# A change to a kernel

A Trainium2 kernel in raw Bass. Each change is traced through the code before it is run; then its result is given, and at the end why.

## The inputs

From the reference program:

~~~python
kernel_name = 'mk_xattn_ffn_d1_seqx_r4_2b2fab'
~~~

The reference program's inputs, by name, type and shape:

~~~text
x: float32 [16, 128, 256]
ctx_1024: float32 [16, 128, 256]
mask_Bx1x1xS2_ik0: int32 [16, 1, 1, 128]
mask_1x1xSxS2_ik0: int32 [1, 1, 128, 128]
L0_xattn_Wq: float32 [256, 256]
L0_xattn_bq: float32 [256]
L0_xattn_Wk: float32 [256, 256]
L0_xattn_bk: float32 [256]
L0_xattn_Wv: float32 [256, 256]
L0_xattn_bv: float32 [256]
L0_ffn_Ws1: float32 [256, 1024]
L0_ffn_bs1: float32 [1024]
L0_ffn_Ws2: float32 [512, 256]
L0_ffn_bs2: float32 [256]
L0_ffn_We1: float32 [12, 256, 1536]
L0_ffn_be1: float32 [12, 1536]
L0_ffn_We2: float32 [12, 768, 256]
L0_ffn_be2: float32 [12, 256]
L0_ffn_Wr: float32 [256, 12]
L0_ffn_br: float32 [12]
~~~

## The kernel

This version passes the check below. Parts that the changes do not touch are left out, as marked.

~~~python
import math
import concourse.bass as bass
from concourse import mybir
P = 128
B, S, D = 16, 128, 256
H, HD = 16, 16
N = B * S
PAIRS = B // 2
E = 12
HR, HS = 3 * D, 2 * D
KC = D // P
TAU = 1.5
EPS = 1e-5
FILL = -1e30
TILES = N // P
SLOTS = (2 * N + (P - 1) * E + (E - 2)) // P
# ... lines 17 to 23 left out
SHARED_ROW, V_ROW, K_ROW, Q_ROW = E, E + 1, E + 2, E + 3
# ... lines 25 to 37 left out
def build(nc, x_d, ctx_d, pad_d, sub_d, wq_d, wk_d, wv_d, bias_d, bst_d, tab_d, ws1_d, ws2_d, w1_d,
# ... lines 39 to 42 left out
    vec, act, pool, pe_ = nc.vector, nc.scalar, nc.gpsimd, nc.tensor
# ... lines 44 to 51 left out
    offset_of = {}
    def put(name, shape, dt, where=at):
        t = nc.alloc_sbuf_tensor_at(name, shape, dt, offset=where[0])
        offset_of[name] = where[0]
        where[0] += (size(shape, dt) + 31) // 32 * 32
        return t
    x_all = put("x_all", [P, TILES * D], f32)
    xn2_all = put("xn2_all", [P, TILES * D], f32)
    const = put("const", [P, C_ALL], f32)
    bias_tab = put("bias_tab", [P, D], f32r)
    sel_s = put("sel_s", [P, P], f32r)
# ... lines 63 to 101 left out
    pad_b = put("pad_b", [P, B * S], i32, own)
    mask_b = put("mask_b", [P, B, S], bf16, own)
    xn2p = put("xn2p", [P, 2, D], f32, own)
    c_raw = put("c_raw", [P, KC, 256], f32, own)
    ctx_next = put("ctx_next", [P, KC, 256], f32, [offset_of["xn2p"]])
    assert own[0] <= nc.sbuf_top, own[0] - nc.sbuf_top
    low = [ring_at]
    wqh = put("wqh", [P, KC, D], f32r, low)
    wql = put("wql", [P, KC, D], f32r, low)
    wkh = put("wkh", [P, KC, D], f32r, low)
    wkl = put("wkl", [P, KC, D], f32r, low)
    wvh = put("wvh", [P, KC, D], f32r, low)
    wvl = put("wvl", [P, KC, D], f32r, low)
    xTh1 = put("xTh1", [P, KC, 256], f32r, low)
    xTl1 = put("xTl1", [P, KC, 256], f32r, low)
    cTh = [put(f"cTh{i}", [P, KC, 256], f32r, low) for i in range(2)]
    cTl = [put(f"cTl{i}", [P, KC, 256], f32r, low) for i in range(2)]
    q_hi = [put(f"q_hi{i}", [P, 2, 256], f32r, low) for i in range(2)]
    q_lo = [put(f"q_lo{i}", [P, 2, 256], f32r, low) for i in range(2)]
    sel_k = put("sel_k", [P, 256], f32r, low)
    sel_q = put("sel_q", [P, 256], f32r, low)
    km_hi = [put(f"km_hi{i}", [P, 2, 2, 2, P], f32r, low) for i in range(2)]
# ... lines 124 to 130 stand in the diff
    upper = put("upper", [P, P], f32, xr)
    upper_b = put("upper_b", [P, P], bf16, xr)
    ones_b = put("ones_b", [P, P], bf16, xr)
    logits = put("logits", [P, TILES, E], f32, xr)
    assert xr[0] <= offset_of["xrow"] + size([P, 2, D], f32)
    fr = [ring_at + ((RING - 1) * SLOT_W + 2 * (W1S + W2S)) * 4]
    probT = put("probT", [P, 4, 4, P], f32, fr)
    prob.append(put("prob3", [P, 2, 4, P], f32, fr))
    assert fr[0] <= ring_at + RING * SLOT_W * 4
    wk1 = [work_at[0]]
    xn1 = put("xn1", [P, 2, D], f32, wk1)
    sub_b = put("sub_b", [P, S], i32, wk1)
    cut_s = put("cut_s", [P, S], f32, wk1)
    assert wk1[0] <= offset_of["hTh0"]
    lg = put("lg", [P, TILES, E], f32, [offset_of["xn1"]])
    yl = [offset_of["y_lo"]]
    att = put("att", [P, D], f32, yl)
    pro = [offset_of["stage1"]]
    wq_raw = put("wq_raw", [P, KC, D], f32, pro)
    wk_raw = put("wk_raw", [P, KC, D], f32, pro)
    wv_raw = put("wv_raw", [P, KC, D], f32, pro)
    pr2 = [offset_of["prob0"]]
    bias_raw = put("bias_raw", [P, D], f32, pr2)
    pr3 = [offset_of["xn2_all"]]
    bias_cut = put("bias_cut", [P, D], f32r, pr3)
    ub = [offset_of["pad_b"]]
    pb = [offset_of["pad_b"]]
# ... lines 158 to 170 left out
    ones_e = put("ones_e", [P, E], f32, [offset_of["rden"]])
# ... lines 172 to 175 left out
    rt = [offset_of["c_raw"] + size([P, KC, 256], f32)]
# ... lines 177 to 181 left out
    assert rt[0] <= offset_of["xgh"]
    rt = [offset_of["up_bias"] + BIAS_W * 4]
    eq = put("eq", [P, TILES, E], f32, rt)
    cnt_i = put("cnt_i", [P, E], i32, rt)
    cnt_s = put("cnt_s", [P, E], i32, rt)
    tiles_e = put("tiles_e", [P, E], f32, rt)
    cum_e = put("cum_e", [P, E], f32, rt)
    assert rt[0] <= offset_of["mask_b"]
    rt = [offset_of["mask_b"]]
    past = put("past", [P, 3, E - 1], f32, rt)
    assert rt[0] <= offset_of["up_bias"] + 2 * BIAS_W * 4
    ga = [ring_at + SLOT_W * 4]
    gath = put("gath", [P, TILES, 2, D], f32, ga)
    ident = const[:, C_ID:C_ID + P]
    ps_s = nc.alloc_psum_tensor("ps_s", [P, 4, 512], f32)
    ps_t = nc.alloc_psum_tensor("ps_t", [P, 2, 512], f32)
    ps_o = nc.alloc_psum_tensor("ps_o", [P, 512], f32)
    ps_x = nc.alloc_psum_tensor("ps_x", [P, 512], f32)
    step_bank = [ps_x[:, :], ps_t[:, 1, :]]
    sum_bank = [ps_t[:, 0, 0:D], ps_o[:, 0:D]]
    hid_bank = [ps_t[:, 0, 0:D], ps_t[:, 1, 0:D], ps_s[:, 3, 0:D]]
    def sem(name):
        return nc.alloc_semaphore(name)
# ... lines 205 to 210 stand in the diff
        "masks_ready", "wk_hi", "wq_hi", "wv_hi", "wk_lo", "wq_lo", "wv_lo"))
    bias_cut_done, bias_ready, cut_ready, c_hi, c_split = map(sem, (
        "bias_cut_done", "bias_ready", "cut_ready", "c_hi", "c_split"))
    scores_ready, shifted, maxed, exp_done, pt_ready, pt_copied, pv_done, normed = map(sem, (
        "scores_ready", "shifted", "maxed", "exp_done", "pt_ready", "pt_copied", "pv_done", "normed"))
    ot_copied, ot_ready = sem("ot_copied"), sem("ot_ready")
    added, idents_ready, setup_ready = sem("added"), sem("idents_ready"), sem("setup_ready")
    router_in, upper_in = sem("router_in"), sem("upper_in")
    v_ones = sem("v_ones")
    xb_ready, xb_hi, xb_free, ln1_var, ln1_rs, ln2_var, ln2_rs, xn1_ready, xn2_ready, xn2_saved = map(sem, (
        "xb_ready", "xb_hi", "xb_free", "ln1_var", "ln1_rs", "ln2_var", "ln2_rs", "xn1_ready",
        "xn2_ready", "xn2_saved"))
    vstep, nstep, ln1_bn, pstep, pstep2, pconv = map(sem, (
        "vstep", "nstep", "ln1_bn", "pstep", "pstep2", "pconv"))
    zero_ready = sem("zero_ready")
    chosen_ready, ranks_ready, tables_ready, rows_ready, scattered, ex_ready, gap_ready = map(sem, (
        "chosen_ready", "ranks_ready", "tables_ready", "rows_ready", "scattered", "ex_ready", "gap_ready"))
    out_rows_ready = sem("out_rows_ready")
    slots_ready, rows_spread = sem("slots_ready"), sem("rows_spread")
    weights_ready, wstep = sem("weights_ready"), sem("wstep")
    xt_ready, xt_hi, xt_lo = map(sem, ("xt_ready", "xt_hi", "xt_lo"))
    xrow_in = [sem("xrow_in0"), sem("xrow_in1")]
    y_out = [sem("y_out0"), sem("y_out1")]
    up_ready = [sem(f"up_ready{i}") for i in range(3)]
    up_copied = [sem(f"up_copied{i}") for i in range(3)]
    first_bias_in, up_bias_in = sem("first_bias_in"), sem("up_bias_in")
    gelu_done = [sem(f"gelu_done{i}") for i in range(3)]
    hid_done = [sem(f"hid_done{i}") for i in range(3)]
    ht_ready = [sem(f"ht_ready{i}") for i in range(3)]
    ht_hi = [sem(f"ht_hi{i}") for i in range(3)]
    ht_lo = [sem(f"ht_lo{i}") for i in range(3)]
    y_ready, y_done, shared_bias_in = map(sem, (
        "y_ready", "y_done", "shared_bias_in"))
    y_half = sem("y_half")
    xg_ready, xg_hi, xg_lo, chunk_up, gated, hidden, hidden_hi, hidden_lo, down_done, sums_ready, sums_done = map(sem, (
        "xg_ready", "xg_hi", "xg_lo", "chunk_up", "gated", "hidden", "hidden_hi", "hidden_lo",
        "down_done", "sums_ready", "sums_done"))
    raw1_in, raw2_in, conv_hi, converted = map(sem, ("raw1_in", "raw2_in", "conv_hi", "converted"))
    gathered = [sem(f"gathered{t}") for t in range(TILES)]
    combined, stored = sem("combined"), sem("stored")
# ... lines 251 to 259 left out
    def batch_in(p):
        return BATCH_OF.get(p) if isinstance(p, int) else None
    def order(p, first, last):
# ... lines 263 to 266 left out
        if isinstance(p, int) and p == 1:
            return ["k", "q", "v", "xT"]
        if isinstance(p, int) and p == PAIRS - 2:
            return ["r", "k", "q", "v", "l", "n", "R", "L"]
        return ["r", "k", "q", "v", "l", "xT"]
    def base_of(p, first):
        if first:
            return len(FIRST)
        if isinstance(p, int) and p in (1, PAIRS - 1):
            return len(FIRST) + 5 if p == 1 else base_of(PAIRS - 2, False) + 8
        return 6 * p + len(FIRST) - 3
    def index_of(s, p, first, last, again=False):
        todo = order(p, first, last)
        return base_of(p, first) + (todo.index(s, todo.index(s) + 1) if again else todo.index(s))
    def bank_of(s, p, first, last, again=False):
        return index_of(s, p if isinstance(p, int) else 0, first, last, again) % 2
# ... lines 283 to 305 left out
        return chunk(g - FRONT_G if g >= FRONT_G else g, c) % 3
    FILLS, FILL_ROWS = 8, REGIONS * REGION // (8 * P)
    LAST_R = base_of(PAIRS - 1, False)
    PAIR_STEPS_END = base_of(PAIRS - 1, False) + len(order(PAIRS - 1, False, True))
    block = nc.Block()
    with block:
        @block.sync
        def _(sp):
            def load_ctx(pp):
                sp.dma_start(c_raw[:, :, :], ctx_d[:, bass.ds(pp * 256, 256)].rearrange("(c p) n -> p c n", p=P))\
                    .then_inc(ctx_in, 16)
            load_ctx(0)
            sp.dma_start(x_all[:, 0:2 * D].rearrange("p (t d) -> p t d", d=D),
                         x_d[0:2 * P, :].rearrange("(t p) d -> p t d", p=P)).then_inc(x_in, 16)
            sp.dma_start(wq_raw[:, :, :], wq_d.rearrange("(c p) n -> p c n", p=P)).then_inc(wq_in, 16)
            sp.dma_start(const[:, P:], const_d[:, P:C_ALL]).then_inc(const_in, 16)
            sp.dma_start(sub_b[:, :], sub_d).then_inc(mask_in, 16)
            sp.dma_start(pad_b[:, 0:MASK_A * S], pad_d[0:MASK_A * S].partition_broadcast(P)).then_inc(mask_in, 16)
            sp.dma_start(wv_raw[:, :, :], wv_d.rearrange("(c p) n -> p c n", p=P)).then_inc(wv_in, 16)
            sp.dma_start(bias_raw[:, :], tab_d).then_inc(bias_in, 16)
            sp.dma_start(x_all[:, 2 * D:4 * D].rearrange("p (t d) -> p t d", d=D),
                         x_d[2 * P:4 * P, :].rearrange("(t p) d -> p t d", p=P)).then_inc(x_next_in, 16)
# ... lines 328 to 333 stand in the diff
            sp.dma_start(upper[:, :], const_d[:, C_UP:]).then_inc(upper_in, 16)
            sp.dma_start(wr[:, :, :], wr_d.rearrange("(c p) n -> p c n", p=P)).then_inc(router_in, 16)
            sp.dma_start(br[:, :], br_d.partition_broadcast(P)).then_inc(router_in, 16)
            sp.wait_ge(c_split, 1)
            load_ctx(2)
            sp.wait_ge(wk_lo, 1)
            sp.wait_ge(wq_lo, 1)
            sp.wait_ge(wv_lo, 1)
            sp.dma_start(stage1[:, 0:W1S].rearrange("p (c n) -> p c n", c=KC),
                         ws1_d.rearrange("(c p) n -> p c n", p=P)).then_inc(shared_in, 16)
            sp.dma_start(stage2[:, 0:W2S].rearrange("p (c n) -> p c n", n=D),
                         ws2_d.rearrange("(c p) n -> p c n", p=P)).then_inc(shared_in, 16)
            sp.dma_start(bst[:, :], bst_d).then_inc(shared_bias_in, 16)
            def fill(c):
                sp.dma_start(rows_in[bass.ds(c * FILL_ROWS * P, FILL_ROWS * P), :]
                             .rearrange("(p r) d -> p (r d)", p=P).rearrange("p (r n) -> p r n", n=2 * D),
                             y_row[:, :, :].rearrange("p (o t) d -> p o (t d)", o=1).broadcast_to([P, FILL_ROWS // 2, 2 * D]))\
                    .then_inc(zero_out, 16)
            sp.wait_ge(zero_ready, 1)
            fill(0)
            def save_xn2(q):
                sp.wait_ge(xn2_ready, q + 1)
# ... lines 356 to 372 left out
            sp.dma_start(rows_out[bass.ds((SLOTS - E) * P, E * P), :]
                         .rearrange("(p r) d -> p (r d)", p=P).rearrange("p (r n) -> p r n", n=2 * D),
                         y_row[:, :, :].rearrange("p (o t) d -> p o (t d)", o=1).broadcast_to([P, E // 2, 2 * D]))\
# ... lines 376 to 380 left out
            def load_slot(s, par):
                row = row_of(s)
                if not (isinstance(s, int) and s < 2):
                    sp.wait_ge(xt_ready, s - 1)
                sp.dma_start(xrow[:, par, :], rows_in[bass.ds(row, P), :]).then_inc(xrow_in[par], 16)
# ... lines 386 to 401 left out
            for t in range(TILES):
                sp.wait_ge(combined, 2 * (t + 1))
                sp.dma_start(out_d[t * P:(t + 1) * P, :], x_all[:, t * D:(t + 1) * D]).then_inc(stored, 16)
            sp.wait_ge(stored, 16 * TILES)
        @block.tensor
        def _(pe):
            def transposes(dst, src, n):
                for c in range(KC):
                    for b in range(n):
                        last = pe_.transpose(dst[:, (c * n + b) * P:(c * n + b + 1) * P],
                                             src[:, b, c * P:(c + 1) * P], ident)
                return last
            def step(s, pp, par, idx, bank, first=False, parts=(0, 1)):
                if not first and 0 in parts:
                    pe.wait_ge(xb_free, idx - 1)
                ps = first_bank[idx] if first else step_bank[bank]
                if s == "xT":
                    pe.wait_ge(xn1_ready, pp + 1)
                    last = transposes(ps, xn1, 2)
                elif s in "qk":
                    wh, wl = (wqh, wql) if s == "q" else (wkh, wkl)
                    hi, lo = (xTh1, xTl1) if s == "q" else (cTh[par], cTl[par])
                    if s == "k" and 0 in parts:
                        pe.wait_ge(c_split, pp + 1)
                    for r in parts:
                        cols = slice(r * P, (r + 1) * P)
                        n = 0
                        for w, t in ((wh, hi), (wh, lo), (wl, hi)):
                            for c in range(KC):
                                last = pe_.matmul(ps[:, r * 256:(r + 1) * 256], w[:, c, cols], t[:, c, :],
                                                  start=n == 0, stop=False)
                                n += 1
                        if s == "k" and first and r == 0:
                            pe.wait_ge(bias_ready, 1)
                        last = pe_.matmul(ps[:, r * 256:(r + 1) * 256], bias_tab[:, cols],
                                          sel_k[:, :] if s == "k" else sel_q[:, :], start=False, stop=True)
                else:
                    for b in parts:
# ... lines 440 to 450 stand in the diff
                if s == "r":
                    pe.wait_ge(xb_free, idx - 1)
                    pe.wait_ge(xn2_ready, q + 1)
                    last = transposes(step_bank[bank], xn2p, 2)
                else:
                    pe.wait_ge(xb_free, router_free)
                    for b in range(2):
                        for c in range(KC):
                            last = pe_.matmul(step_bank[bank][:, b * E:(b + 1) * E], xn2T[:, c, b * P:(b + 1) * P],
                                              wr[:, c, :], start=c == 0, stop=c == KC - 1)
                last.then_inc(xb_ready, 1)
            def ranks(ps, batch):
                t0, t1 = BATCHES[batch]
                out = ps[:, 0:(t1 - t0) * E]
                pe_.matmul(out, upper_b[:, :], chosen[:, t0:t1, :].rearrange("p t e -> p (t e)"), start=True, stop=False)
                if batch:
                    pe_.matmul(out.rearrange("p (t e) -> p t e", e=E), ones_b[:, :],
                               before_b[:, batch - 1:batch, :].broadcast_to([P, t1 - t0, E]), start=False, stop=False)
                for j in range(t0, t1 - 1):
                    k = t1 - 1 - j
                    last = pe_.matmul(out[:, (j + 1 - t0) * E:].rearrange("p (t e) -> p t e", e=E), ones_b[:, :],
                                      chosen[:, j:j + 1, :].broadcast_to([P, k, E]), start=False, stop=j == t1 - 2)
# ... lines 473 to 477 left out
            def scores(p, par, b):
                if not (isinstance(p, int) and p == 0 and b == 0):
                    pe.wait_ge(shifted, (p * 2 + b) * 2)
                for j in range(4):
                    pe_.matmul(ps_s[:, j, :].rearrange("p (g t) -> p g t", g=4), ident_b[:, :],
                               mask_b[:, bass.ds(p * 2 + b, 1), :].broadcast_to([P, 4, P]), start=True, stop=False)
                for r in range(2):
                    for n, (q, k) in enumerate(((q_hi, km_hi), (q_lo, km_hi), (q_hi, km_lo))):
                        for j in range(4):
                            rows = slice(32 * j, 32 * j + 32)
                            last = pe_.matmul(ps_s[:, j, r * 256:(r + 1) * 256].rearrange("p (a t) -> p a t", a=2),
# ... lines 489 to 491 left out
            def prob_transposes(batch, odd, g, bank=0, copied=0):
                pe.wait_ge(exp_done, batch * 2 + g // 2 + 1)
                if not (isinstance(batch, int) and batch == 0 and g == 0):
                    pe.wait_ge(pt_copied, batch * 4 + g - copied)
                for j in range(4):
                    last = pe_.transpose(ps_t[:, bank, j * P:(j + 1) * P], prob[2 * odd + g // 2][:, g % 2, j, :], ident)
                last.then_inc(pt_ready, 1)
            def values(b, par, batch, groups=(0, 1, 2, 3)):
                for g in groups:
                    pe.wait_ge(pt_copied, batch * 4 + g + 1)
                    if g == 0 and not (isinstance(batch, int) and batch == 0):
                        pe.wait_ge(normed, batch)
                    for j in range(4):
                        last = pe_.matmul(ps_o[32 * j:32 * j + VW, g * P:(g + 1) * P], v_sb[par][:, b, 4 * g + j, :],
                                          probT[:, g, j, :], start=True, stop=True)
                    last.then_inc(pv_done, 1)
            def out_transposes(batch):
                pe.wait_ge(ot_copied, batch + 1)
                for g in range(4):
                    last = pe_.transpose(ps_o[:, g * P:(g + 1) * P], outT[:, g * P:(g + 1) * P], ident)
                last.then_inc(ot_ready, 1)
            SPIN = 1
            def spin(n, out=ps_o[:, 0:D]):
                for _ in range(n):
                    pe_.matmul(out, y_row[:, 0, 0:P], y_row[:, 1, :], start=True, stop=True)
# ... lines 517 to 532 left out
            def x_group(g):
# ... lines 534 to 538 left out
                for c in range(KC):
                    for b in range(2):
                        a = (2 * g + b) * D + c * P
                        last = pe_.transpose(ps_x[:, (2 * c + b) * P:(2 * c + b + 1) * P], xn2_all[:, a:a + P], ident)
# ... lines 543 to 568 left out
                def put(s, parts=(0, 1), again=False):
                    if s not in todo:
                        return
                    idx, bank = index_of(s, p, first, last, again), bank_of(s, p, first, last, again)
                    if s == "n":
                        rank_step(idx, bank, batch_in(p))
                    elif s in ("r", "l"):
                        router(s, p - 2, idx, bank, index_of("v", p, first, last))
                    elif s in ("R", "L"):
                        router(s.lower(), p - 1, idx, bank, index_of("R", p, first, last) + 1)
                    else:
                        step(s, p + (2 if s == "xT" and (again or not first) else 1), 1 - par, idx, bank, parts=parts)
# ... lines 581 to 626 left out
            def chunk_ups(g, c, place):
# ... lines 628 to 636 left out
                for half in range(2):
                    n = 0
                    for off, x in ((0, xgh), (0, xgl), (W1S, xgh)):
                        for k in range(KC):
                            last = pe_.matmul(ps_s[:, c, half * D:(half + 1) * D],
# ... lines 642 to 645 left out
            def chunk_down(g, c, place):
# ... lines 647 to 654 left out
                for t in range(2):
                    out = sum_bank[t]
                    pe_.matmul(out, hTh[b][:, t, :], weights(place, a, D), start=c == 0, stop=False)
                    pe_.matmul(out, hTh[b][:, t, :], weights(place, a + D, D), start=False, stop=False)
                    last = pe_.matmul(out, hTl[b][:, t, :], weights(place, a, D), start=False, stop=False)
                last.then_inc(down_done, 1)
                if c == CHUNKS - 1:
                    for t in range(2):
                        last = pe_.matmul(sum_bank[t], sel_s[:, :], bias_tab[:, :],
                                          start=False, stop=True)
                    last.then_inc(sums_ready, 1)
            def up(s, i, place):
                if isinstance(s, int) and s == 0:
# ... lines 668 to 670 left out
                for x, off in ((xTh, 0), (xTh, W1R), (xTl, 0)):
                    for c in range(KC):
                        last = pe_.matmul(ps_s[:, i, :], x[:, c, :], weights(place, off + c * 2 * HR + i * 2 * D, 2 * D),
# ... lines 674 to 676 left out
            def hid_transposes(s, i):
                pe.wait_ge(hid_done[i], s + 1)
                for c in range(2):
                    last = pe_.transpose(hid_bank[i][:, c * P:(c + 1) * P], ag[i][:, 0, c * P:(c + 1) * P], ident)
                last.then_inc(ht_ready[i], 1)
            def x_slot(s, par, turn):
                pe.wait_ge(xrow_in[par], (turn + 1) * 16)
                if isinstance(s, int) and s == 0:
                    pe.wait_ge(xg_lo, FRONT_G)
                for c in range(KC):
                    last = pe_.transpose(ps_x[:, c * P:(c + 1) * P], xrow[:, par, c * P:(c + 1) * P], ident)
                last.then_inc(xt_ready, 1)
            def down(s, place):
                pe.wait_ge(ht_lo[PIECES - 1], s + 1)
                if not (isinstance(s, int) and s == 0):
                    pe.wait_ge(y_done, s)
                for i in range(PIECES):
                    for c in range(2):
                        a = 2 * W1R + (2 * i + c) * 2 * D
                        pe_.matmul(ps_o[:, :], hTh[i][:, c, :], weights(place, a, 2 * D), start=i == 0 and c == 0, stop=False)
                        last = pe_.matmul(ps_o[:, 0:D], hTl[i][:, c, :], weights(place, a, D), start=False,
                                          stop=i == PIECES - 1 and c == 1)
                last.then_inc(y_ready, 1)
            def last_ranks():
# ... lines 701 to 705 left out
                pe_.matmul(out, ones_b[:, :], before_b[:, len(BATCHES) - 2, :], start=True, stop=False)
                for j in range(t0, t1):
                    last = pe_.matmul(out, ones_b[:, :], chosen[:, j, :], start=False, stop=j == t1 - 1)
                last.then_inc(ranks_ready, 1)
            def slot_rows():
                pe.wait_ge(slots_ready, 1)
                for j in range(3):
                    last = pe_.matmul(ps_t[:, 1, j * SLOTS:(j + 1) * SLOTS], slot_col[:, j:j + 1].broadcast_to([P, P]),
# ... lines 714 to 821 left out
        def _(sc):
# ... lines 823 to 826 left out
            def step(s, par, idx, bank, first=False):
                ps = first_bank[idx] if first else step_bank[bank]
                sc.wait_ge(xb_ready, idx + 1)
                if s == "xT":
                    act.activation(xTh1[:, :, :], ps[:, :].rearrange("p (c n) -> p c n", c=KC),
                                   ACT.Identity).then_inc(xb_hi, 1)
                elif s == "q":
                    act.activation(q_hi[par][:, :, :], ps[:, :].rearrange("p (r n) -> p r n", r=2), ACT.Identity)\
                        .then_inc(xb_hi, 1)
                elif s == "k":
                    for a, col in ((0, C_EVEN), (1, C_ODD)):
                        last = act.activation(keys_of(km_hi[par], a), ps[:, :], ACT.Identity, scale=const[:, col:col + 1])
                    last.then_inc(xb_hi, 1)
                else:
                    sc.wait_ge(xb_free, idx)
                    act.activation(v_sb[par][:, :, :, 0:HD],
                                   ps[:, :].rearrange("p (b h d) -> p b h d", b=2, h=H), ACT.Identity)\
                        .then_inc(xb_free, 1)
            def prob_copy(batch, g, bank=0):
                sc.wait_ge(pt_ready, batch * 4 + g + 1)
                if not (isinstance(batch, int) and batch == 0):
# ... lines 848 to 857 left out
            def router(s, idx, bank):
                if s == "r":
                    ps = step_bank[bank]
                    sc.wait_ge(xb_ready, idx + 1)
                    sc.wait_ge(xb_free, idx)
                    act.activation(xn2T[:, :, :], ps[:, :].rearrange("p (c n) -> p c n", c=KC), ACT.Identity)\
# ... lines 864 to 899 left out
                def put(s, again=False):
                    if s not in todo:
                        return
                    idx, bank = index_of(s, p, first, last, again), bank_of(s, p, first, last, again)
                    if s in ("r", "R"):
                        router("r", idx, bank)
                    else:
                        step(s, 1 - par, idx, bank)
# ... lines 908 to 963 left out
            def hid_hi(s, i):
                sc.wait_ge(ht_ready[i], s + 1)
                if isinstance(s, int) and s == 0:
# ... lines 967 to 971 left out
            def x_hi(s):
                sc.wait_ge(xt_ready, s + 1)
                if not (isinstance(s, int) and s == 0):
# ... lines 975 to 1043 left out
        def _(ve):
            own_steps = [0]
            def chain(ins):
                own_steps[0] += 1
                ins.then_inc(vstep, 1)
                ve.wait_ge(vstep, own_steps[0])
            def ln1_stats(pp):
                for b in range(2):
                    vec.bn_stats(bn1[:, b, :], x_all[:, bass.ds((pp * 2 + b) * D, D)]).then_inc(ln1_bn, 1)
                ve.wait_ge(ln1_bn, pp * 2 + 2)
                if not (isinstance(pp, int) and pp == 0):
                    ve.wait_ge(xn1_ready, pp)
                vec.memset(tick[:, :], 0.0)
                for b in range(2):
                    last = vec.bn_aggr(mv1[:, b, :], bn1[:, b, :])
                last.then_inc(ln1_var, 1)
            vec.memset(half[:, :], -0.5)
            vec.memset(eps[:, :], EPS).then_inc(setup_ready, 1)
            vec.memset(euler[:, :], math.e)
            vec.memset(minus[:, :], -1.0)
            vec.memset(y_row[:, :], 0.0).then_inc(zero_ready, 1)
            for par in range(2):
                vec.memset(v_sb[par][:, :, :, HD + 1:VW], 0.0)
                vec.memset(v_sb[par][:, :, :, HD:HD + 1], 1.0).then_inc(v_ones, 1)
# ... lines 1068 to 1074 stand in the diff
                vec.tensor_scalar(bias_cut[:, :], bias_raw[:, :], const[0:P, C_LOB:C_LOB + 1], None, ALU.mult)\
                    .then_inc(bias_cut_done, 1)
                ve.wait_ge(bias_cut_done, 1)
                vec.tensor_tensor(bias_tab[:, :], bias_raw[:, :], bias_cut[:, :].bitcast(f32), ALU.subtract)\
                    .then_inc(bias_ready, 1)
            ve.wait_ge(x_in, 16)
            ln1_stats(0)
            ve.wait_ge(wk_hi, 1)
            vec.tensor_tensor(wkl[:, :, :], wk_raw[:, :, :], wkh[:, :, :].bitcast(f32), ALU.subtract).then_inc(wk_lo, 1)
            ve.wait_ge(wq_hi, 1)
            vec.tensor_tensor(wql[:, :, :], wq_raw[:, :, :], wqh[:, :, :].bitcast(f32), ALU.subtract).then_inc(wq_lo, 1)
            ve.wait_ge(ln1_rs, 1)
            for b in range(2):
                last = vec.tensor_scalar(xn1[:, b, :], x_all[:, b * D:(b + 1) * D], mv1[:, b, 0:1], rs1[:, b:b + 1],
                                         ALU.subtract, ALU.mult)
            last.then_inc(xn1_ready, 1)
            tables()
            def step(s, par, idx, hi_idx, bank, first=False):
                ps = first_bank[idx] if first else step_bank[bank]
                ve.wait_ge(xb_hi, hi_idx + 1)
                if s == "xT":
                    vec.tensor_tensor(xTl1[:, :, :], ps[:, :].rearrange("p (c n) -> p c n", c=KC),
                                      xTh1[:, :, :].bitcast(f32), ALU.subtract).then_inc(xb_free, 1)
                elif s == "q":
                    vec.tensor_tensor(q_lo[par][:, :, :], ps[:, :].rearrange("p (r n) -> p r n", r=2),
                                      q_hi[par][:, :, :].bitcast(f32), ALU.subtract).then_inc(xb_free, 1)
                else:
                    for a, col in ((0, C_EVEN), (1, C_ODD)):
                        last = vec.scalar_tensor_tensor(keys_of(km_lo[par], a), ps[:, :], const[:, col:col + 1],
                                                        keys_of(km_hi[par], a).bitcast(f32), ALU.mult, ALU.subtract)
                    last.then_inc(xb_free, 1)
            def router(s, q, idx, bank):
                ps = step_bank[bank]
                if s == "l":
                    ve.wait_ge(xb_ready, idx + 1)
                    ve.wait_ge(xb_free, idx)
                    vec.tensor_tensor(logits[:, bass.ds(q * 2, 2), :], ps[:, 0:2 * E].rearrange("p (t e) -> p t e", e=E),
                                      br[:, :].rearrange("p (o e) -> p o e", o=1).broadcast_to([P, 2, E]), ALU.add)\
                        .then_inc(xb_free, 1)
            def mask_part(b0, b1):
                vec.scalar_tensor_tensor(mask_b[:, b0:b1, :], pad_b[:, b0 * S:b1 * S].rearrange("p (b t) -> p b t", t=S), 0.0,
                                         cut_s[:, :].rearrange("p (o t) -> p o t", o=1).broadcast_to([P, b1 - b0, S]),
# ... lines 1117 to 1134 left out
            def softmax_max(U, n, batch):
                ve.wait_ge(scores_ready, batch + 1)
                if not (isinstance(U, int) and U == 0):
                    ve.wait_ge(shifted, U)
                vec.tensor_reduce(nmax[:, :, :], group_scores(n), AX.X, ALU.max, negate=True).then_inc(maxed, 1)
            def softmax_add(U, n):
                src = group_scores(n)
                ve.wait_ge(maxed, U + 1)
                if not (isinstance(U, int) and U < 4):
                    ve.wait_ge(pt_ready, 2 * (U - 3))
                vec.tensor_tensor(prob[n][:, :, :, :].rearrange("p a j t -> p j a t"), src,
                                  nmax[:, :, :].rearrange("p j (a o) -> p j a o", o=1).broadcast_to([P, 4, 2, P]), ALU.add)\
                    .then_inc(shifted, 1)
            def softmax_shift(U, n, batch, between=None):
                softmax_max(U, n, batch)
                if between:
                    between()
                softmax_add(U, n)
            def norm(p, b):
                ve.wait_ge(ot_ready, p * 2 + b + 1)
                o = ps_o[:, :].rearrange("p (h d) -> p h d", d=VW)
                vec.reciprocal(rden[:, :], o[:, :, HD]).then_inc(nstep, 1)
                ve.wait_ge(nstep, (p * 2 + b) * 2 + 1)
                vec.tensor_tensor(att[:, :].rearrange("p (h d) -> p h d", d=HD), o[:, :, 0:HD],
                                  rden[:, :].rearrange("p (h o) -> p h o", o=1).broadcast_to([P, H, HD]), ALU.mult)\
                    .then_inc(normed, 1)
# ... lines 1161 to 1166 stand in the diff
                vec.bn_stats(bn2[:, b, :], xs).then_inc(nstep, 1)
                if b == 1:
                    ve.wait_ge(nstep, (p * 2 + b) * 2 + 2)
                    vec.memset(tick[:, :], 0.0)
                    for i in range(2):
                        last = vec.bn_aggr(mv2[:, i, :], bn2[:, i, :])
                    last.then_inc(ln2_var, 1)
            def ln2_apply(q):
                ve.wait_ge(ln2_rs, q + 1)
                if not (isinstance(q, int) and q == 0):
                    ve.wait_ge(xn2_saved, q * 16)
                for b in range(2):
                    last = vec.tensor_scalar(xn2p[:, b, :], x_all[:, bass.ds((q * 2 + b) * D, D)], mv2[:, b, 0:1],
                                             rs2[:, b:b + 1], ALU.subtract, ALU.mult)
                last.then_inc(xn2_ready, 1)
            rank = const[:, C_RANK:C_RANK + E].rearrange("p (o e) -> p o e", o=1)
            region = const[:, C_REGION:C_REGION + E].rearrange("p (o e) -> p o e", o=1)
            def over_experts(a, shape):
                return a.rearrange("p (t o) -> p t o", o=1).broadcast_to(shape)
            def choose_best(k, batch):
                t0, t1 = BATCHES[batch]
                shape = [P, t1 - t0, E]
# ... lines 1189 to 1193 left out
                chain(vec.tensor_tensor(q, q, rank.broadcast_to(shape), ALU.mult))
            def choose_one(k, batch):
# ... lines 1196 to 1200 left out
                chain(vec.tensor_tensor(pick, rank.broadcast_to(shape), over_experts(b, shape), ALU.is_equal))
                if k == 0:
                    chain(vec.scalar_tensor_tensor(l, pick, FILL, l, ALU.mult, ALU.add))
                else:
# ... lines 1205 to 1207 left out
                    if batch:
                        chain(vec.tensor_reduce(before_f[:, :], chosen[:, 0:t0, :].rearrange("p t e -> p e t"),
                                                AX.X, ALU.add))
                        vec.tensor_copy(before_b[:, batch - 1, :], before_f[:, :])
                    vec.tensor_tensor(chosen[:, t0:t1, :], pick1[:, t0:t1, :], pick2[:, t0:t1, :], ALU.add)\
# ... lines 1213 to 1216 left out
            def positions(ps, batch):
                t0, t1 = BATCHES[batch]
                return vec.tensor_tensor(pos[:, t0:t1, :], ps[:, 0:(t1 - t0) * E].rearrange("p (t e) -> p t e", e=E),
                                         region.broadcast_to([P, t1 - t0, E]), ALU.add)
            def row_number(k, batch):
# ... lines 1222 to 1224 left out
                chain(vec.tensor_reduce(best[:, t0:t1], eq[:, t0:t1, :], AX.X, ALU.add))
# ... lines 1226 to 1249 left out
            def pair(p, par, first, last):
# ... lines 1251 to 1254 left out
                def put(s, again=False):
                    if s not in todo:
                        return
                    idx, bank = index_of(s, p, first, last, again), bank_of(s, p, first, last, again)
                    if s == "n":
                        rank_step(idx, bank, batch_in(p))
                    elif s in ("l", "L"):
                        router("l", p - (2 if s == "l" else 1), idx, bank)
                    else:
                        step(s, 1 - par, idx, hi_index(s, p, first, again), bank)
# ... lines 1265 to 1274 left out
                else:
# ... lines 1276 to 1281 left out
                    if isinstance(p, int) and p == 1:
# ... lines 1283 to 1285 left out
                    if isinstance(p, int) and p == PAIRS - 2:
# ... lines 1287 to 1295 left out
                if isinstance(p, int) and p == PAIRS - 2:
# ... lines 1297 to 1301 left out
                if isinstance(p, int) and p == PAIRS - 2:
# ... lines 1303 to 1312 left out
            def out_places():
                shape = [P, TILES, E]
                chain(vec.tensor_tensor(pos[:, :, :], pos[:, :, :],
                                        base_e[:, :].rearrange("p (o e) -> p o e", o=1).broadcast_to(shape), ALU.add))
            def out_row(k, rows):
                pick = (pick1, pick2)[k]
                chain(vec.tensor_tensor(eq[:, :, :], pos[:, :, :], pick[:, :, :], ALU.mult))
                chain(vec.tensor_reduce(rows, eq[:, :, :], AX.X, ALU.add))
# ... lines 1321 to 1327 left out
            def last_positions():
# ... lines 1329 to 1332 left out
                chain(vec.tensor_scalar(cnt_i[:, :], bank[:, (t1 - t0) * E:(t1 - t0 + 1) * E], float(P - 1), None, ALU.add))
            def tile_counts():
# ... lines 1335 to 1337 left out
                chain(vec.tensor_tensor_scan(cum_e[:, :], ones_e[:, :], tiles_e[:, :], 0.0, ALU.mult, ALU.add))
            def slot_columns():
                chain(vec.tensor_copy(tab_cum[:, :], cum_e[:, :]))
                chain(vec.tensor_scalar(tab_out[:, 0:1], tab_cum[:, E - 2:E - 1], 1.0, None, ALU.add))
# ... lines 1342 to 1347 left out
                chain(vec.tensor_reduce(slot_col[:, :], past[:, :, :], AX.X, ALU.add))
                chain(vec.scalar_tensor_tensor(slot_f[:, :], slot_col[:, 2:3], -1.0, part, ALU.mult, ALU.add))
                vec.scalar_tensor_tensor(slot_col[:, 2:3], slot_col[:, 0:1], float(REGION // P), slot_f[:, :],
                                         ALU.mult, ALU.add).then_inc(slots_ready, 1)
# ... lines 1352 to 1354 left out
            def slot_tables():
                ve.wait_ge(rows_spread, 1)
                expert, place, row = (ps_t[:, 1, j * SLOTS:(j + 1) * SLOTS] for j in range(3))
                vec.tensor_scalar(tab_out[:, :], tab_half[:, :], 16.0, None, ALU.mult)
                vec.tensor_scalar(tab_row[:, :], row, float(P), None, ALU.mult)
                vec.tensor_copy(tab_ring[:, :], place)
                vec.tensor_scalar(tab_need[:, :], expert, 2.0, None, ALU.add).then_inc(tables_ready, 1)
            def chunk_gate(g, c):
# ... lines 1363 to 1368 left out
                vec.scalar_tensor_tensor(ag[b][:, 0, :], ps_s[:, c, 0:D], bst[:, c:c + 1], ag[b][:, 1, :],
                                         ALU.add, ALU.mult).then_inc(hidden, 1)
# ... lines 1371 to 1375 left out
            def sums(g):
                ve.wait_ge(sums_ready, g + 1)
                for t in range(2):
                    a = x_all[:, (2 * g + t) * D:(2 * g + t + 1) * D]
                    last = vec.tensor_tensor(a, sum_bank[t], a, ALU.add)
                last.then_inc(sums_done, 1)
            def add_bias(s, i, place):
# ... lines 1383 to 1385 left out
                if not (isinstance(s, int) and s == 0):
                    ve.wait_ge(ht_ready[i], s)
                vec.tensor_tensor(ag[i][:, :, :].rearrange("p a n -> p (a n)"), ps_s[:, i, :], bias, ALU.add)\
# ... lines 1389 to 1400 left out
            def y_low(s, place):
                bias = up_bias[:, bass.ds(place, 1), 2 * HR:BIAS_W].rearrange("p o n -> p (o n)")
                ve.wait_ge(y_ready, s + 1)
                vec.tensor_tensor(y_lo[:, :], ps_o[:, D:2 * D], bias, ALU.add).then_inc(y_half, 1)
            def y_copy(s, par, turn):
                if not (isinstance(turn, int) and turn == 0):
                    ve.wait_ge(y_out[par], 16 * turn)
                ve.wait_ge(y_half, s + 1)
                vec.tensor_tensor(y_row[:, par, :], ps_o[:, 0:D], y_lo[:, :], ALU.add).then_inc(y_done, 1)
# ... lines 1410 to 1508 left out
            def combine(t):
# ... lines 1510 to 1513 left out
                a = x_all[:, t * D:(t + 1) * D]
                for k in range(2):
                    vec.scalar_tensor_tensor(a, gath[:, t, k, :], w_top[:, k, t:t + 1], a, ALU.mult, ALU.add)\
# ... lines 1517 to 1558 left out
        def _(gp):
            def rstd(var_sem, out_sem, mv, ve_t, rs_t, q, step_sem):
                gp.wait_ge(var_sem, q + 1)
                pool.tensor_tensor(ve_t[:, :], mv[:, :, 1], eps[:, :], ALU.add).then_inc(step_sem, 1)
                gp.wait_ge(step_sem, q + 1)
                pool.tensor_tensor(rs_t[:, :], ve_t[:, :], half[:, :], ALU.pow).then_inc(out_sem, 1)
            def convert(src, hi_ap, lo_ap, count, ahead_of_last=None):
                n = src.shape[1]
                for c in range(0, n, PIECE):
                    last = pool.tensor_scalar(hi_ap[:, c:c + PIECE], src[:, c:c + PIECE], 1.0, 0.0, ALU.mult, ALU.add)
# ... lines 1569 to 1576 left out
            def convert_down(src, both_ap, count):
                both = both_ap.rearrange("p (c h n) -> p c h n", h=2, n=D)
                raw = src.rearrange("p (c n) -> p c n", n=D)
                for c in range(0, raw.shape[1], 2):
                    last = pool.tensor_scalar(both[:, c:c + 2, 0, :], raw[:, c:c + 2, :], 1.0, 0.0, ALU.mult, ALU.add)
# ... lines 1582 to 1584 left out
                    last = pool.tensor_tensor(both[:, c:c + 2, 1, :], raw[:, c:c + 2, :],
                                              both[:, c:c + 2, 0, :].bitcast(f32), ALU.subtract)
                return last
            SH, PIECE = RING - 1, 512
            def split_ctx(q):
                raw = ctx_next if q == 1 else c_raw
                if q == 1:
                    gp.wait_ge(ctx_next_in, 16)
                else:
                    gp.wait_ge(ctx_in, 16 * max(q, 1))
                if q >= 2:
                    gp.wait_ge(xb_free, index_of("v", q - 3, q == 3, False) + 1 if q > 2 else FIRST.index("v") + 1)
                hi, lo = cTh[q % 2], cTl[q % 2]
                pool.tensor_scalar(hi[:, :, :], raw[:, :, :], 1.0, 0.0, ALU.mult, ALU.add).then_inc(c_hi, 1)
                gp.wait_ge(c_hi, q + 1)
                pool.tensor_tensor(lo[:, :, :], raw[:, :, :], hi[:, :, :].bitcast(f32), ALU.subtract).then_inc(c_split, 1)
            def normalise_x(q):
                rstd(ln1_var, ln1_rs, mv1, ve1, rs1, q, pstep)
                gp.wait_ge(ln1_rs, q + 1)
                if q:
                    gp.wait_ge(xb_ready, first_step("xT", q - 1) + 1)
                for b in range(2):
# ... lines 1607 to 1612 stand in the diff
                if s == "xT":
                    return index_of(s, max(q - 2, 0), q <= 2, False, q == 2)
                return index_of(s, q - 1, q == 1, False)
            split_ctx(0)
            gp.wait_ge(setup_ready, 1)
            rstd(ln1_var, ln1_rs, mv1, ve1, rs1, 0, pstep)
            gp.wait_ge(xn1_ready, 1)
            gp.wait_ge(wv_hi, 1)
# ... lines 1621 to 1626 stand in the diff
                for c in range(0, W1S, PIECE):
                    last = pool.tensor_scalar(ring[:, SH, c:c + PIECE], shared_w1[:, c:c + PIECE], 1.0, 0.0, ALU.mult, ALU.add)
                last.then_inc(conv_hi, 1)
            def shared_up_lo(c0, c1):
                gp.wait_ge(conv_hi, 1)
                for c in range(c0, c1, PIECE):
                    pool.tensor_tensor(ring[:, SH, W1S + c:W1S + c + PIECE], shared_w1[:, c:c + PIECE],
                                       ring[:, SH, c:c + PIECE].bitcast(f32), ALU.subtract)
            def shared_down():
                convert_down(stage2[:, 0:W2S], ring[:, SH, 2 * W1S:2 * W1S + 2 * W2S], 2).then_inc(converted, 1)
            def load_raw1(e):
                gp.dma_start(stage1[:, :].rearrange("p (c n) -> p c n", c=KC),
                             w1_d[e, :, :].rearrange("(c p) n -> p c n", p=P)).then_inc(raw1_in, 16)
            def load_raw2(e):
                gp.dma_start(stage2[:, :].rearrange("p (c n) -> p c n", n=D),
                             w2_d[e, :, :].rearrange("(c p) n -> p c n", p=P)).then_inc(raw2_in, 16)
            def paced_scatters(tiles, step):
                for i, t in enumerate(tiles):
                    gp.wait_ge(pt_ready, step + i + 1)
                    scatter(t)
            def first_w1(ahead_of_last):
                gp.wait_ge(raw1_in, 16)
# ... lines 1649 to 1694 left out
            def load_up_bias(e):
                gp.dma_start(up_bias[:, e % RING, :],
                             bias_d[e, 0:BIAS_W].partition_broadcast(P))\
# ... lines 1698 to 1736 left out
            for e in range(2, E):
                if e == 2:
                    gp.wait_ge(sums_done, FRONT_G)
                else:
                    done = gp.value_load(tab_cum[0:1, e - RING:e - RING + 1], min_val=1, max_val=SLOTS)
                    gp.wait_ge(y_done, done)
                    pool.tensor_tensor(ptick[:, :], half[:, 0:1], half[:, 0:1], ALU.add)
# ... lines 1744 to 1746 left out
            pool.tensor_tensor(ptick[:, :], half[:, 0:1], half[:, 0:1], ALU.add)
# ... lines 1748 to 1756 left out
            def choice_weights():
                in_order, swapped, one, two = top[:, 1, :], top[:, 0, :], best[:, :], ex[:, :]
                gp.wait_ge(ex_ready, 1)
                pool.tensor_scalar(w_part[:, :], ex[:, :], 1.0, 0.0, ALU.add, ALU.add).then_inc(wstep, 1)
                pool.tensor_scalar(swapped, in_order, -1.0, 1.0, ALU.mult, ALU.add).then_inc(wstep, 1)
# ... lines 1762 to 1766 left out
                for k, (first, second) in enumerate(((one, two), (two, one))):
# ... lines 1768 to 1770 left out
                    last = pool.tensor_tensor(w_top[:, k, :], w_top[:, k, :], w_part[:, :], ALU.add)
# ... lines 1772 to 1782 left out
            pool.tensor_tensor(ptick[:, :], half[:, 0:1], half[:, 0:1], ALU.add)
# ... lines 1784 to 1794 left out
def kernel(**inputs):
# ... lines 1796 to 1813 left out
    for r in (0, ROWS):
        tab[r + SHARED_ROW] = arr("L0_ffn_bs2")
        tab[r + V_ROW] = arr("L0_xattn_bv")
        tab[r + K_ROW] = bk
        tab[r + Q_ROW] = bq
# ... lines 1819 to 1844 left out
~~~

## The check

Each version is built for the chip and then run in the instruction-level simulator with its race detector on. The run must end, and the outputs must be finite and agree with the reference within bounds. A version can fail by a data race, a semaphore race, a deadlock, NaN or inf, wrong values, a read of memory that it has not written, or a refusal by the build. The simulator fills memory that was never written with NaN and refuses most reads of bytes that still belong to an earlier tile. The race detector takes semaphore waits and drains, with what follows from them, as order. Queue order serves between TensorE's matmuls and transposes, except in the row-tile case below; on another engine it does not order a compute instruction's write after an earlier compute instruction's read, whatever the distance. It also counts as data races, when nothing orders them, two engines on one PSUM bank and 32-partition quadrant, reads included; two matmuls from different row tiles of one tiling mode into one bank and quadrant; and two Pool instructions in which different Q7 cores both read or both write the same 16 partitions, the cores being counted from each operand's start partition. A wait on an engine's compute instruction covers its earlier compute instructions. Most reads of SBUF or PSUM bytes last written under another tensor's name are refused, padding included.

## Change 1, to the kernel above

~~~diff
--- before.py
+++ after.py
@@ -124,7 +124,7 @@
     km_lo = [put(f"km_lo{i}", [P, 2, 2, 2, P], f32r, low) for i in range(2)]
     v_sb = [put(f"v_sb{i}", [P, 2, H, VW], f32, low) for i in range(2)]
     prob = [put(f"prob{i}", [P, 2, 4, P], f32, low) for i in range(3)]
-    sel_v = put("sel_v", [P, P], f32r, low)
+    bv = put("bv", [P, D], f32, [offset_of["hTl2"]])
     ident_b = put("ident_b", [P, P], bf16, low)
     assert low[0] <= ring_at + 2 * SLOT_W * 4, low[0] - ring_at - 2 * SLOT_W * 4
     xr = [offset_of["xrow"]]
@@ -205,6 +205,7 @@
     ident_in, const_in, x_in, x_next_in, x_third_in, x_rest_in, ctx_in, ctx_next_in, wq_in, wk_in, wv_in = map(sem, (
         "ident_in", "const_in", "x_in", "x_next_in", "x_third_in", "x_rest_in", "ctx_in", "ctx_next_in",
         "wq_in", "wk_in", "wv_in"))
+    bv_in, biased = sem("bv_in"), sem("biased")
     bias_in, mask_in, pad_rest_in, zero_out, shared_in = map(sem, (
         "bias_in", "mask_in", "pad_rest_in", "zero_out", "shared_in"))
     masks_ready, wk_hi, wq_hi, wv_hi, wk_lo, wq_lo, wv_lo = map(sem, (
@@ -328,6 +329,7 @@
             sp.dma_start(ctx_next[:, :, :], ctx_d[:, 256:512].rearrange("(c p) n -> p c n", p=P)).then_inc(ctx_next_in, 16)
             sp.dma_start(x_all[:, 4 * D:6 * D].rearrange("p (t d) -> p t d", d=D),
                          x_d[4 * P:6 * P, :].rearrange("(t p) d -> p t d", p=P)).then_inc(x_third_in, 16)
+            sp.dma_start(bv[:, :], tab_d[V_ROW, :].partition_broadcast(P)).then_inc(bv_in, 16)
             sp.dma_start(pad_b[:, MASK_A * S:], pad_d[MASK_A * S:].partition_broadcast(P)).then_inc(pad_rest_in, 16)
             sp.dma_start(x_all[:, 6 * D:].rearrange("p (t d) -> p t d", d=D),
                          x_d[6 * P:, :].rearrange("(t p) d -> p t d", p=P)).then_inc(x_rest_in, 16)
@@ -440,11 +442,9 @@
                         n = 0
                         for t, w in ((cTh[par], wvh), (cTh[par], wvl), (cTl[par], wvh)):
                             for c in range(KC):
-                                pe_.matmul(ps[:, b * D:(b + 1) * D], t[:, c, b * P:(b + 1) * P], w[:, c, :],
-                                           start=n == 0, stop=False)
+                                last = pe_.matmul(ps[:, b * D:(b + 1) * D], t[:, c, b * P:(b + 1) * P], w[:, c, :],
+                                                  start=n == 0, stop=n == 5)
                                 n += 1
-                        last = pe_.matmul(ps[:, b * D:(b + 1) * D], sel_v[:, :], bias_tab[:, :],
-                                          start=False, stop=True)
                 if 1 in parts:
                     last.then_inc(xb_ready, 1)
             def router(s, q, idx, bank, router_free=None):
@@ -1068,7 +1068,7 @@
             vec.memset(ones_b[:, :], 1.0)
             def tables():
                 ve.wait_ge(const_in, 16)
-                for t, row, n in ((sel_v, V_ROW, P), (sel_s, SHARED_ROW, P), (sel_k, K_ROW, 256), (sel_q, Q_ROW, 256)):
+                for t, row, n in ((sel_s, SHARED_ROW, P), (sel_k, K_ROW, 256), (sel_q, Q_ROW, 256)):
                     vec.tensor_scalar(t[:, :], const[0:P, C_ROW:C_ROW + 1].broadcast_to([P, n]), float(row), None,
                                       ALU.is_equal)
                 ve.wait_ge(bias_in, 16)
@@ -1161,6 +1161,8 @@
             def residual(p, b):
                 ve.wait_ge(normed, p * 2 + b + 1)
                 xs = x_all[:, bass.ds((p * 2 + b) * D, D)]
+                if b == 0:
+                    ve.wait_ge(biased, 2 if isinstance(p, int) and p == 0 else p + 1)
                 vec.tensor_tensor(xs, xs, att[:, :], ALU.add).then_inc(added, 1)
                 ve.wait_ge(added, p * 2 + b + 1)
                 vec.memset(tick[:, :], 0.0)
@@ -1607,6 +1609,14 @@
                     last = pool.tensor_scalar(xn1[:, b, :], x_all[:, (2 * q + b) * D:(2 * q + b + 1) * D], mv1[:, b, 0:1],
                                               rs1[:, b:b + 1], ALU.subtract, ALU.mult)
                 last.then_inc(xn1_ready, 1)
+                add_value_bias(q)
+            def add_value_bias(q):
+                if q == 1:
+                    gp.wait_ge(bv_in, 16)
+                gp.wait_ge(xn1_ready, max(q, 1) + 1)
+                xs = x_all[:, q * 2 * D:(q + 1) * 2 * D].rearrange("p (t d) -> p t d", d=D)
+                pool.tensor_tensor(xs, xs, bv[:, :].rearrange("p (o d) -> p o d", o=1).broadcast_to([P, 2, D]), ALU.add)\
+                    .then_inc(biased, 1)
             def first_step(s, q):
                 if q == 0:
                     return FIRST.index(s)
@@ -1621,6 +1631,7 @@
             pool.tensor_tensor(wvl[:, :, :], wv_raw[:, :, :], wvh[:, :, :].bitcast(f32), ALU.subtract).then_inc(wv_lo, 1)
             normalise_x(1)
             split_ctx(1)
+            add_value_bias(0)
             shared_w1 = stage1[:, 0:W1S]
             def shared_up_hi():
                 gp.wait_ge(shared_in, 32)
~~~

### Trace

1. The hunks in order.
- Allocation: `sel_v` (512 B) leaves `low`. `bv` [P,256] f32 appears at `offset_of["hTl2"]`. `ident_b` moves down 512 B.
- Semaphores `bv_in` and `biased` are added.
- Sync: one DMA loads `tab_d[V_ROW, :]`, broadcast over 128 partitions, into `bv`.
- Tensor: the v step loses its `sel_v` × `bias_tab` matmul. `stop=n == 5` closes the group and `last` is the weight matmul.
- Vector `tables()`: the `sel_v` row goes.
- Vector `residual`: at b == 0 it waits on `biased`.
- Pool: `add_value_bias(q)` ends `normalise_x(q)`, and `add_value_bias(0)` runs after `split_ctx(1)`. It touches `x_all`, `bv`, `xn1_ready` and `biased`.

2. Does moving the bias keep the value? Before, v = W·c + bv, and the output was sum(p·v)/sum(p), where the divisor is the ones column `HD` read by `reciprocal`. The bias comes out of that quotient as exactly bv, a fully masked row included, because the maximum is subtracted and the sum stays positive. `att` has columns (h d), flat 0..255, the same as bv. The residual becomes (x + bv) + att. The arithmetic agrees.

3. Is `tab_d[V_ROW]` the full fp32 bias? The host writes `tab[r + V_ROW] = arr("L0_xattn_bv")` for r in (0, ROWS). The split into high and low occurs on chip through `bias_cut`. Row 13 is therefore unrounded. The broadcast has the form of `bias_d[e, 0:BIAS_W].partition_broadcast(P)`, and the destination is [128,256].

4. V matmuls: three (t, w) pairs times KC=2 give n = 0..5. n=0 has start and n=5 has stop, for b=0 and then b=1. The start of b=1 clears the bank's written bits, as the Trainium skill states on the PSUM page, but data stays and group b=0 is already complete in columns 0..255. `last` is bound whenever 1 is in `parts`, and `then_inc(xb_ready, 1)` keeps its count.

5. Did the removed matmul carry a wait? It had none. `bias_ready` is waited on in the first k step, still present. K and q still read `sel_k`, `sel_q` and `bias_tab`, whose writes are unchanged. No printed use of `sel_v` remains. `ident_b` [P,P] bf16 moves by 512 B, is still 32-byte aligned, and `low` shrinks, so its assertion holds.

6. Bytes of `bv`: 256×4 = 1024 B. `hTl2` is a [P, 2, 128] operand of 4-byte elements by `hTl[i][:, c, :]`, also 1024 B. Does an attention-time buffer cover it? `xn1`, `sub_b` and `cut_s` end at or before `hTh0` by assertion. `lg` starts at `xn1`, and `att` sits at `y_lo`. The declaration of `hTl2` is left out, as are some aliases, so a full map cannot be formed. The printed placements show no clash.

7. Who overwrites `bv`? `hTl[2]` is written in the shared FFN chunks and later. These use `ps_s`, `ps_t` and `ps_o`, the attention banks. The last bv read is q=7, ahead of `biased` = 8, and `residual(7, 0)` waits for 8. The chunk code on vector comes after that wait if the FFN follows the pairs, as the bank sharing indicates; the exact writer line is left out. Reads inside the FFN follow writes under the name `hTl2`.

8. First read of bv: the first call of `add_value_bias` is q=1, and it waits `bv_in` ≥ 16. One DMA increments it by 16. q=0 comes later on the same queue and is covered by that wait. The sync queue before this DMA holds only unconditional loads, so it is issued without a dependency.

9. Counts of `biased`: q=1 gives 1, q=0 gives 2, q=2 gives 3, and so to q=7, which gives 8. Waits: p=0 wants 2; p=1 wants 2, which is met after q=1's; p=2 wants 3; a middle p=4 wants 5, supplied by q=4; p=7 wants 8. Each wait covers its pair. Pool is the only incrementer, so no other increment can stand in.

10. Pool write of `x_all` against earlier reads, q=1: vector's `bn_stats` on pair 1 are followed by `bn_aggr` with `ln1_var`. `rstd` waits `ln1_var` ≥ 2, covering the earlier vector instructions. Pool's own two normalising reads end in `xn1_ready` = 2, and `gp.wait_ge(xn1_ready, max(q, 1) + 1)` waits for 2 before the write. For q=5 it waits for 6. The write-after-read on Pool has a real wait.

11. q=0: vector normalises pair 0 and raises `xn1_ready` to 1. Pool waited `xn1_ready` ≥ 1 before going on, and here waits for 2. Both the vector reads and `bn_stats` of pair 0 are ordered. Could Pool's increment reach 1 first? No: Pool's increment comes after `gp.wait_ge(xn1_ready, 1)`.

12. Pool write against the vector residual: the residual reads and writes columns of tile 2p after the `biased` wait at b=0. Tile 2p+1 at b=1 is the same Pool instruction, already waited for by vector. `ln2_apply` and `combine` follow the residual. The input DMAs to `x_all` precede `bn_stats`, so they precede Pool's write through `ln1_var`; the waits for later pairs on vector are left out but unchanged.

13. Pool to Pool: successive adds touch different column ranges of `x_all`, and all operands start at partition 0, so core k stays on its own 16 partitions. Operand legality: f32 SBUF inputs and output, shape [128,2,256], a step-0 middle dimension on bv, output exactly equal to its first input. No PSUM is involved.

14. Could the new wait close a cycle? `residual(0, 0)` needs Pool through `normalise_x(1)`, `split_ctx(1)` and `add_value_bias(0)`. Those need `ln1_var` ≥ 2, xT(0) ready, `ctx_next_in` and `bv_in`. Pair 0 has 5 steps by `len(FIRST) + 5`, and contains xT for q=1 and again for q=2, so pair 1's statistics are needed at its first step. That fits `ln1_stats(1)` before `residual(0, 0)`; the calling lines are left out. For p=q≥2, xT(q) is consumed in pair q-2, so Pool's `normalise_x(q)` and its immediate add finish well before `residual(q, 0)`. No cycle appears.

15. Weighing: no printed line yields a fault. The riskiest new access is the in-place Pool write of `x_all`, closed by `gp.wait_ge(xn1_ready, max(q, 1) + 1)` on one side and the `biased` wait on the other. What stays open is hidden aliasing at `hTl2` and the vector order in pair 0. The forecast is a pass.

Verdict before the run: it passes the check (chance of passing: 84 in 100).

### Result

The version passed the check. It also gave the right result on a Trainium2 chip.

## Why change 1 passed

A near version failed with a data race:

~~~text
RaceCondition: Single-core race (core 0)
WRITE(x_all_49) without proper synchronization with prior op READ(x_all_49) which is Pool instruction #13, but this WRITE is only synchronized with Pool instructions through #12.
Prior Instruction I-8320 :  PL TensorScalarPtr wait:S[xb_ready]>=1 out=[dt.float32@xn1_136_set:[[512, 128], [1, 256]]] in=[dt.float32@x_all_49_set+512:[[4096, 128], [1, 256]], dt.float32@mv1_62_set:[[4, 128], [1, 1]], dt.float32@rs1_64_set:[[2, 128], [1, 1]]] op0=AluOpType.subtract reverse0=False op1=AluOpType.mult reverse1=False apply_transpose=False is_tensor_scalar_addr=False is_scalar_tensor_tensor=False is_tensor_tensor_scan=False negate_second_output=False 
[cut]
~~~

From that version to this one:

~~~diff
--- before.py
+++ after.py
@@ -1614,4 +1614,5 @@
                 if q == 1:
                     gp.wait_ge(bv_in, 16)
+                gp.wait_ge(xn1_ready, max(q, 1) + 1)
                 xs = x_all[:, q * 2 * D:(q + 1) * 2 * D].rearrange("p (t d) -> p t d", d=D)
                 pool.tensor_tensor(xs, xs, bv[:, :].rearrange("p (o d) -> p o d", o=1).broadcast_to([P, 2, D]), ALU.add)\
~~~

The riskiest access is Pool's in-place add into `x_all` inside `add_value_bias(q)`. Just before it, `normalise_x(q)` has Pool read the same pair's columns to form `xn1`. The check's rule is that, outside TensorE, queue order does not order a compute instruction's write after an earlier compute instruction's read. The order comes from `last.then_inc(xn1_ready, 1)` and `gp.wait_ge(xn1_ready, max(q, 1) + 1)`. For q=1 the wait is 2, for q=7 it is 8. A wait on the last read covers the earlier one.

The near version lacks only that wait. Its message names a Pool read of `x_all_49` at `+512` into `xn1_136`, behind `xb_ready`>=1. Element 512 is 2·D, the first tile of pair 1, so this is the b=0 read of `normalise_x(1)`. The write is not printed; it is likely the q=1 add, ordered only through Pool instruction #12 while the read is #13.

For q=0 the readers of x are on vector, and Pool's earlier `gp.wait_ge(xn1_ready, 1)` covers them. On the other side, `ve.wait_ge(biased, ...)` holds the residual: 2 for p=0, because q=1 is added before q=0, and p+1 afterwards.

The trace in hindsight. Step 10 decided it: it named Pool's own normalising reads and the `xn1_ready` wait that the near version lacks. Steps 9, 11 and 12 closed the rest of the `x_all` order, and their counts recompute. 

Steps 6 and 7 rested on left-out lines: the declaration of `hTl2`, other aliases and its first writer. Step 12 left the later pairs' input waits unseen, and step 14 the place of `ln1_stats(1)` before `residual(0, 0)`. The pass settles these for the simulator: no clash at `hTl2`, no cycle. The chip run gave the right result as well.

To carry over. When an in-place update is added on Pool after reads of the same SBUF columns, look for a semaphore wait on the last of those reads, and check separately that every later reader or writer on another engine waits for the update, with the count matched to the order in which the updates are issued.
